# A change to a kernel

A Trainium2 kernel in raw Bass. Each change is traced through the code before it is run; then its result is given, and at the end why.

## The kernel

This version passes the check below. Parts that the changes do not touch are left out, as marked.

~~~python
from contextlib import ExitStack
import numpy as np
import concourse.bass as bass
from concourse import mybir
F32 = mybir.dt.float32
F16 = mybir.dt.float16
ALU = mybir.AluOpType
ACT = mybir.ActivationFunctionType
AX = mybir.AxisListType
P = 128
EPS = 1e-5
H = 16
VS = 32.0
EXP_SHIFT = 8 * 0.6931471805599453
VS16 = float(np.array([VS, VS], np.float16).view(np.float32)[0])
class Settle:
    def __init__(self, engine, sem):
        self.engine, self.sem, self.n = engine, sem, 0
    def __call__(self, ins):
        self.n += 1
        ins.then_inc(self.sem, 1)
        self.engine.wait_ge(self.sem, self.n)
def bc(ap, axis, shape):
    return ap.unsqueeze(axis).to_broadcast(shape)
def by_rows(region, a, n):
    return region[:, 0:a * n].rearrange("p (a n) -> p a n", a=a)
def perceiver_kernel(nc, d, out):
    _, N_TOK, D = d["x"].shape
    _, M, C = d["ctx_768"].shape
    NE = d["L0_ffn_Wg"].shape[1]
# ... lines 31 to 33 left out
    NT = M // P
    CH = 7
    NCH = NT // CH
    assert NT % CH == 0
    CW = CH * C
    MAXC = 448
    MAXB = 2
    CLEN = CH * P
    assert CLEN == MAXB * MAXC
    CB = C - P
    NF, NF1 = F0 // P, F1 // P
    with ExitStack() as ctx:
        def sb(name, shape, dt):
            return ctx.enter_context(nc.sbuf_tensor(name, shape, dt))
        def sem(name):
            return ctx.enter_context(nc.semaphore(name))
# ... lines 50 to 52 left out
        q_all = sb("q_all", [P, 5, H * P], F16)
        q_max, q_one, q_two = (q_all[:, n, :] for n in range(3))
        spare = q_all[:, 3:5, :].rearrange("p a b -> p (a b)")
        scratch = q_all[:, :, :].rearrange("p a b -> p (a b)").bitcast(F32)
# ... lines 57 to 66 left out
        v16 = sb("v16", [P, 2 * 8 * 130], F16)
        cp = wv16[:, 0:2, :].rearrange("p a n -> p (a n)").bitcast(F32).rearrange("p (k n) -> p k n", k=4)
        W = sb("W", [P, 15680], F32)
# ... lines 70 to 73 left out
        att = sb("att", [P, 1024], F32)
# ... lines 75 to 81 left out
        small = sb("small", [P, 400], F32)
        minus_half = sb("minus_half", [P, 1], F32)
        ps = ctx.enter_context(nc.psum_tensor("ps", [P, 8, 512], F32))
# ... lines 85 to 88 left out
        def dram(name, shape, dt=F16):
            return nc.dram_tensor(name, shape, dt, kind="Internal").ap()
        ld_x, ld_bias, ld_w, ld_w2, st_out = (sem(n) for n in ("ld_x", "ld_bias", "ld_w", "ld_w2", "st_out"))
        ld_exp0 = [sem(f"ld_exp0_{e}") for e in range(NE)]
# ... lines 93 to 98 left out
        st_hi, st_low = ([sem(f"st_{part}{n}") for n in range(3)] for part in ("hi", "low"))
        POOL_SPLITS = 4
        COLS_IN, TAIL_IN, GATE_IN = 6 * 16, 13 * 16, 15 * 16
        EARLY = 40
        PROJ_IN = (16, 4 * 16)
        WV_IN = (2 * 16, 4 * 16)
        REST_IN = (3 * 16, 4 * 16)
        dve_own, pool_own = sem("dve_own"), sem("pool_own")
        bk_made = sem("bk_made")
        constants, rows_blank, keys_const = sem("constants"), sem("rows_blank"), sem("keys_const")
# ... lines 109 to 121 left out
        values_summed, values_hi, values_hi_act, values_made = (
            sem(n) for n in ("values_summed", "values_hi", "values_hi_act", "values_made"))
        values0_summed, values0_out = sem("values0_summed"), sem("values0_out")
        sums_read = sem("sums_read")
        scored, exped, low_made, weighed, att_made = (
            sem(n) for n in ("scored", "exped", "low_made", "weighed", "att_made"))
        wo_turned, wo_in, att_parts = sem("wo_turned"), sem("wo_in"), sem("att_parts")
        low_placed = sem("low_placed")
        outT_made, outT_turned = sem("outT_made"), sem("outT_turned")
        tail_blank, cp_blank = sem("tail_blank"), sem("cp_blank")
        sa_centred, sa_exped, sa_turned, sa_copied = (
            sem(n) for n in ("sa_centred", "sa_exped", "sa_turned", "sa_copied"))
        step_pe, step_act, step_dve = sem("step_pe"), sem("step_act"), sem("step_dve")
        gate_in, gate_exped, gate_made, gate_pr = (sem(n) for n in ("gate_in", "gate_exped", "gate_made", "gate_pr"))
        x_made = sem("x_made")
        hid_summed, hid_made, hid_act, exp_summed, exp_added = (
            sem(n) for n in ("hid_summed", "hid_made", "hid_act", "exp_summed", "exp_added"))
        CL, row = {}, 0
        for name, n in (("L0_xattn_bq", 2), ("L0_xattn_bk", 2), ("L0_xattn_bv", 2), ("L0_xattn_b1", 4),
                        ("L0_attn_c_attn_b", 4), ("L0_ffn_b1", NE * F0 // P)):
            CL[name] = row
            row += n
        BR = {name: n for n, name in enumerate(("L0_xattn_b2", "L0_attn_c_attn_b", "L0_attn_c_proj_b",
                                                "L1_xattn_bo", "L0_ffn_bg"))}
        def col(name, i):
            return cols[:, CL[name] + i:CL[name] + i + 1]
        def row_select(name):
            return ident[0:8, BR[name]:BR[name] + 1].to_broadcast([8, P])
        class XA:
            pass
        L0, L1 = XA(), XA()
# ... lines 153 to 184 left out
        SECOND_SHIFT = 8
        L0.gw, L1.gw = 256, 512
        L1.vw, L1.per_bank = 2 * L1.dh + 2, 3
        QUERIES = (1, 2)
        W1_OFF, W2_OFF, CA_OFF = 7616, 8640, 9664
        FIRST = 4
        def half_of(t):
            return int(t >= FIRST)
        def wview(off, a, b):
            return W[:, off:off + a * b].rearrange("p (a b) -> p a b", a=a)
        def v_tile(n):
            w = 8 * L1.vw
            return v16[:, n % 2 * w:(n % 2 + 1) * w].rearrange("p (h c) -> p h c", h=8)
# ... lines 198 to 204 left out
        def heads_of(L, u):
            h = u // (L.hp // 2) * L.hp + u % (L.hp // 2)
            return h, h + L.apart
# ... lines 208 to 225 left out
        def turns_of1():
            turns = [("keys", 0, 0)]
            for b in range(L1.nB):
                if b + 1 < L1.nB:
                    turns.append(("keys", b + 1, 0))
                c, i = L1.blocks[b]
                turns += [("max", c, j) for j in heads_of(L1, i)]
            return turns
        TURNS = (turns_of0(), turns_of1())
        def pairs_of(L):
            pairs, before, last = [], [], {}
            for i, (kind, n, h) in enumerate(TURNS[L.n]):
                if L is L0:
                    pair = i % 4
                else:
                    pair = n % 2 if kind == "keys" else 2 + h % 2
                pairs.append(pair)
                before.append(last.get(pair))
                last[pair] = i
            return pairs, before
        (PAIR0, BEFORE0), (PAIR1, BEFORE1) = pairs_of(L0), pairs_of(L1)
        PAIR, BEFORE = (PAIR0, PAIR1), (BEFORE0, BEFORE1)
        def is_direct(L, h):
            return h // L.apart % 2 == 1
        def among(L, h):
            return h // (2 * L.apart) * L.apart + h % L.apart
        def by_kind(L, t):
            t = t.rearrange("p (a j k) -> p a j k", j=2, k=L.apart)
            return t[:, :, 0, :], t[:, :, 1, :]
        N_RED, N_COP, N_MRG, PREV = {}, {}, {}, {}
# ... lines 256 to 266 left out
        def n_max(L, c, h):
            place = 2 * (h % L.hp % L.apart if L is L0 else 0) + h // L.apart % 2
            return L.n * NCH * H + L.place[c, h // L.hp] * L.hp + place + 1
        def k_part(L, b, part):
            return L.k_parts[2 * ((L.k0 + b) % 3) + part]
        def part_stores(L, c, g=0):
            last = L.k0 + L.place[c, (g + 1) * (L.nI // L.ng) - 1]
            return [16 * ((last - n) // 3 + 1) for n in range(3)]
# ... lines 275 to 294 left out
        VPARTS = ((0, 2), (2, 4), (4, 6), (6, CH))
# ... lines 296 to 302 left out
        def s_bank(i):
            return ps[:, i % 3, :]
        def v_bank(i):
            return ps[:, 3 + i % 2, 0:L1.gw]
        def n_scored1(g, t, j):
            return 2 * NT + (g * NT + t) * 2 + j + 1
        def out_cols(h):
            o = (h % L1.per_bank) * L1.vw
            return ps[:, O1_BANK + h // L1.per_bank, o:o + L1.vw]
        def p_split(part, b, j):
            o = (2 * part + b) * 1024 + j * 512
            return p16_flat[:, o:o + 512]
# ... lines 315 to 318 left out
        EXPERT0 = 2 * (E0_STAGE, E0_VALUES, E0_KEYS, E0_PROBS)
        halves = [t[:, n * (M // 2):(n + 1) * (M // 2)].bitcast(F32) for n in range(2) for t in (ctxT_a_hi, ctxT_a_lo, ctxT_b)]
        EXPERT1 = [r[:, 0:3072] for r in halves] + [W[:, 0:3072], W[:, 3072:6144]]
        wa, wr = by_rows(W[:, 14336:14848], 2, D), by_rows(W[:, 14848:14864], 2, NE)
        sa_attT = scratch[:, 0:2 * P].rearrange("p (a q) -> p a q", a=2)
        ff_hT = scratch[:, 256:256 + 4 * P].rearrange("p (a q) -> p a q", a=4)
        q_half = scratch[:, 0:512].rearrange("p (j a q) -> p j a q", j=2, a=2)
        kT = scratch[:, 512:768].rearrange("p (a q) -> p a q", a=2)
        sa_prob = scratch[:, 768:768 + 2048].rearrange("p (s q) -> p s q", s=H)
        sa_probT = scratch[:, 2816:2816 + 2048].rearrange("p (s q) -> p s q", s=H)
        v_tok = att[:, 512:512 + D + 16]
        per_sum, sa_out = scratch[:, 0:512], scratch[:, 512:1024]
        def sa_slot(h):
            return h % 8 // 2 * 4 + h // 8 * 2 + h % 2
        wT = scratch[0:8, 4480:4480 + P]
        hT2 = [scratch[:, 1024 * n:1024 * (n + 1)].rearrange("p (f q) -> p f q", f=NF) for n in range(2)]
        attT1 = scratch[:, 0:1024].rearrange("p (a q) -> p a q", a=8)
        prob, mask = scratch[:, 0:128], scratch[:, 128:256]
        probT, va_rows = scratch[:, 256:384], scratch[0:1, 384:768]
        fuse = [scratch[:, 1024 * n:1024 * n + NF1 * P].rearrange("p (f q) -> p f q", f=NF1) for n in range(2)]
        sig = [scratch[:, 1024 * n + 512:1024 * n + 512 + NF1 * P] for n in range(2)]
        g_pr, g_w = small[:, 240:248], small[:, 248:256]
        PE_AT, PE_HID, PE_FFN, PE_Q, PE_K, PE_V, PE_SC, PE_SUM, PE_AV, PE_PR = range(1, 11)
        PE_WT, PE_B2, PE_WO, PE_VS, PE_VT, PE_VY = range(11, 17)
        A_K, A_VTOK, A_WT, A_VEXP, A_VT = range(1, 6)
        D_AT, D_HID, D_Q, D_PT, D_ATT, D_VCEN, D_VROWS = range(1, 8)
        def sync(sp):
            def load_blocks(s, region, src):
                a, n = src.shape[0] // P, src.shape[1]
                sp.dma_start(by_rows(region, a, n), src.rearrange("(a p) n -> p a n", p=P)).then_inc(s, 16)
            def load_split(s, region, src):
                n = src.shape[1]
                sp.dma_start(region[:, 0:n], src[0:P, :]).then_inc(s, 16)
                sp.dma_start(region[0:CB, n:2 * n], src[P:C, :]).then_inc(s, 16)
            ctx_dram = d["ctx_768"][0].rearrange("(p t) c -> p (t c)", p=P)
            def load_chunk(c):
                if c >= 3:
                    sp.wait_ge(ctx_hi_cast, c - 2)
                    sp.wait_ge(ctx_split, c - 2)
                sp.dma_start(ctx32[c % 3], ctx_dram[:, c * CW:(c + 1) * CW]).then_inc(ld_ctx[c % 3], 16)
            def store_keys(L, b):
                c, i = L.blocks[b]
                n = L.k0 + b
                rows, ks = slice(i * P, (i + 1) * P), slice(c * CLEN, (c + 1) * CLEN)
                sp.wait_ge(keys_hi, n + 1)
                sp.dma_start(L.dram[0][rows, ks], k_part(L, b, 0)).then_inc(st_hi[n % 3], 16)
                sp.wait_ge(keys_low, n + 1)
                sp.dma_start(L.dram[1][rows, ks], k_part(L, b, 1)).then_inc(st_low[n % 3], 16)
            def wait_stores(L, c, g=0):
                for n, value in enumerate(part_stores(L, c, g)):
                    sp.wait_ge(st_hi[n], value)
                    sp.wait_ge(st_low[n], value)
            def load_keys0(c):
                wait_stores(L0, c)
                if c >= 2:
                    sp.wait_ge(scored, 2 * (c - 1) * CH)
                for r, part in enumerate((0, 1, 0)):
                    src = L0.dram[part][:, c * CLEN:(c + 1) * CLEN].rearrange("(s p) k -> p s k", p=32)
                    sp.dma_start(KW0[c % 2][32 * r:32 * (r + 1), :, :], src).then_inc(ld_keys[c % 2], 16)
            def store_values(c):
                for u, own in enumerate((slice(0, 4 * VT0), slice(4 * VT0, VROW))):
                    sp.wait_ge(values0_out, 4 * c + 2 * u + 2)
                    sp.dma_start(values_dram[c, :, own], v_out[:, own]).then_inc(st_val[u], 16)
            def load_values0(c):
                for u in range(2):
                    sp.wait_ge(st_val[u], 16 * (c + 1))
                if c >= 2:
                    sp.wait_ge(weighed, (c - 1) * CH)
                sp.dma_start(v_in[c % 2], values_dram[c]).then_inc(ld_val[c % 2], 16)
# ... lines 388 to 445 left out
            for i in range(4):
                sp.dma_start(cp[32 * i:32 * i + 16, :, :], proj[i]).then_inc(ld_cp, 16)
            def load_expert0(e):
                load_blocks(ld_exp0[e], EXPERT0[e][0], d["L0_ffn_W1"][e])
                load_blocks(ld_exp0[e], EXPERT0[e][1], d["L0_ffn_W2"][e])
            for c in range(2, NCH):
                load_keys0(c)
                load_values0(c)
            sp.wait_ge(scored, 2 * NT)
            load_expert0(0)
            load_expert0(2)
            sp.wait_ge(weighed, NT)
            load_expert0(1)
            load_expert0(3)
            for e in range(4):
                sp.wait_ge(exp_summed, e + 1)
                load_expert0(e + 4)
            sp.wait_ge(exp_summed, 5)
            load_blocks(ld_w, L1.wq, d["L1_xattn_Wq"])
            load_split(ld_w, L1.wk, d["L1_xattn_Wk"])
            sp.wait_ge(q_projected, 3)
            sp.wait_ge(wk_made, 2)
            load_split(ld_wv, L1.wv, d["L1_xattn_Wv"])
            load_blocks(ld_w2, L1.wo, d["L1_xattn_Wo"])
            def load_part1(e, n):
                name = ("L1_ffn_kernel_gating_EDF", "L1_ffn_kernel_up_EDF", "L1_ffn_kernel_down_EFD")[n]
                load_blocks(ld_exp1[e], EXPERT1[e][:, 1024 * n:1024 * (n + 1)], d[name][e])
            def load_expert1(e):
                for n in range(3):
                    load_part1(e, n)
            for b in range(L1.nB):
                store_keys(L1, b)
# ... lines 478 to 504 left out
        def gpsimd(pool):
            settle = Settle(pool, pool_own)
            def rsqrt_var(k):
                rstd = small[:, 8:9]
                pool.wait_ge(ln_var, k + 1)
                pool.tensor_tensor(rstd, rstd, minus_half[:, :], ALU.pow).then_inc(ln_rstd, 1)
            def split_weights16(w, dst, n, low=None):
                top, rest = w[:, 0:n], w[0:CB, n:2 * n]
                settle(pool.tensor_scalar(top, top, VS, None, ALU.mult))
                settle(pool.tensor_copy(dst[:, 0, :], top))
                settle(pool.tensor_tensor(dst[:, 1, :], top, dst[:, 0, :], ALU.subtract))
                settle(pool.tensor_scalar(rest, rest, VS, None, ALU.mult))
                settle(pool.tensor_copy(dst[0:CB, 2, :], rest))
                settle(pool.tensor_tensor(dst[0:CB, 3, :], rest, dst[0:CB, 2, :], ALU.subtract))
                ins = pool.tensor_copy(dst[CB:P, 2, :], rest)
                if low is not None:
                    ins = pool.tensor_copy(low, dst[0:CB, 3, :])
                return ins
# ... lines 523 to 546 left out
            bk = CL["L0_xattn_bk"]
            pool.tensor_scalar(bk_scaled, cols[:, bk:bk + 2], VS, None, ALU.mult).then_inc(bk_made, 1)
            pool.wait_ge(bk_made, 1)
            for g in range(2):
# ... lines 551 to 588 left out
            rsqrt_var(2)
            pool.wait_ge(step_pe, PE_B2)
            pool.memset(q_two[CB:P, :].bitcast(F32), 0.0).then_inc(rows_blank, 1)
            pool.wait_ge(rows_blank, 2)
# ... lines 593 to 626 left out
        def tensor(pe):
            def mm(out_, lhsT, rhs, start, stop, **kw):
                return pe.matmul(out_, lhsT, rhs, start=start, stop=stop, **kw)
            def turn_xn(k, bank):
                pe.wait_ge(ln_xn, k + 1)
                pe.transpose(ps[:, bank, 0:P], xn[:, 0:P], ident[:, :])
                pe.transpose(ps[:, bank, P:2 * P], xn[:, P:2 * P], ident[:, :]).then_inc(ln_turned, 1)
            def project_q(L):
                wq = by_rows(L.wq, 2, L.inner)
                pe.wait_ge(ld_w, PROJ_IN[L.n])
                pe.wait_ge(ln_made, 1 if L is L0 else 4)
                for i in range(L.nI):
                    o = ps[:, 7, i * P:(i + 1) * P] if L is L0 else ps[:, 6 + i // 4, i % 4 * P:(i % 4 + 1) * P]
                    for a in range(2):
                        ins = mm(o, wq[:, a, i * P:(i + 1) * P], xnT[:, a, :], a == 0, a == 1)
                    if L is L0 or i == L.nI - 1:
                        ins.then_inc(q_projected, 1)
            def turn_ab(c, slot):
                c16 = ctx16[c % 4]
                hi, b = (ps[:, 2 * slot + n, :].bitcast(F16) for n in range(2))
                pe.wait_ge(ctx_split, c + 1)
                for t in range(CH):
                    pe.transpose(hi[:, t * P:(t + 1) * P], c16[:, t, 0:P], ident16[:, :])
                for t in range(CH):
                    s = slice(t * P, (t + 1) * P)
                    k = half_of(t)
                    pe.transpose(b[k * CB:(k + 1) * CB, s], c16[:, t, P:C], ident16[:, :])
                    ins = pe.transpose(b[(1 - k) * CB:(2 - k) * CB, s], c16[:, t, C + P:2 * C], ident16[:, :])
                ins.then_inc(ab_turned, 1)
            def turn_lo(c, slot):
                lo = ps[:, 2 * slot, :].bitcast(F16)
                for t in range(CH):
                    ins = pe.transpose(lo[:, t * P:(t + 1) * P], ctx16[c % 4][:, t, C:C + P], ident16[:, :])
                ins.then_inc(lo_turned, 1)
# ... lines 661 to 681 left out
            def value_products(o, k, wv_low, vs):
                ks = slice(k * P, (k + 1) * P)
                mm(o, ctxT_a_hi[:, ks], wv16[:, 0, vs], True, False)
                mm(o, ctxT_a_hi[:, ks], wv16[:, 1, vs], False, False)
                mm(o, ctxT_a_lo[:, ks], wv16[:, 0, vs], False, False)
                mm(o, ctxT_b[:, ks], wv16[:, 2, vs], False, False)
                return mm(o, ctxT_b[:, ks], wv_low[half_of(k % CH)][:, vs], False, True)
            def values0(c, u, slot):
                pe.wait_ge(wv_made, 1)
                a, b = VPARTS[u]
                for t in range(a, b):
                    k = c * CH + t
                    ins = value_products(ps[:, 2 * slot, (t - a) * L0.gw:(t - a + 1) * L0.gw], k, L0.wv_low,
                                         slice(0, L0.gw))
                ins.then_inc(values0_summed, 1)
            def score_pair(L, c, h, slots):
                b = L.place[c, h // L.hp]
                pe.wait_ge(keys_hi, L.k0 + b + 1)
                for n in range(MAXB):
                    for j in range(2):
                        rows, hj = slice(64 * j, 64 * (j + 1)), h + j * L.apart
                        ins = mm(ps[:, 2 * slots[j] + n, 0:MAXC], q_max[rows, hj * P:(hj + 1) * P],
                                 k_part(L, b, 0)[rows, n * MAXC:(n + 1) * MAXC], True, True)
                        if n == MAXB - 1:
                            ins.then_inc(max_scored, 1)
# ... lines 707 to 815 left out
            def attend1():
# ... lines 817 to 820 left out
                for g in range(2):
                    for t in range(NT + 1):
                        if t < NT:
# ... lines 824 to 833 left out
                            if i == FIRST:
                                pe.wait_ge(low_placed, 1)
                            value_products(v_bank(i), t, L1.wv_low, slice(g * L1.gw, (g + 1) * L1.gw)).then_inc(values_summed, 1)
                            if g == 0 and t == 0:
                                pe.wait_ge(q_placed, 2)
# ... lines 839 to 861 left out
            def add_causal(r):
                mm(ps[:, 4 + r, :], ident[:, :], bc(causal[:, :], 1, [P, 4, P]), True, False, skip_group_check=True)
# ... lines 864 to 928 left out
            def hidden0(e):
                b = e % 2
                w1 = by_rows(EXPERT0[e][0], 2, F0)
                pe.wait_ge(ld_exp0[e], 32)
                if e >= 2:
                    pe.wait_ge(hid_made, 2 * (e - 1))
                for k in range(NF // 4):
                    for j in range(4):
                        f = 4 * k + j
                        for a in range(2):
                            ins = mm(ps[:, 2 + 2 * b + k, j * P:(j + 1) * P], w1[:, a, f * P:(f + 1) * P], xnT[:, a, :],
                                     a == 0, a == 1)
                    ins.then_inc(hid_summed, 1)
            def down0(e):
                b = e % 2
                w2 = by_rows(EXPERT0[e][1], NF, D)
                pe.wait_ge(hid_made, 2 * (e + 1))
                if e >= 2:
                    pe.wait_ge(exp_added, e - 1)
                for f in range(NF):
                    ins = mm(ps[:, 6 + b, 0:D], hT2[b][:, f, :], w2[:, f, :], f == 0, f == NF - 1)
                ins.then_inc(exp_summed, 1)
            for e in range(NE + 1):
                if e < NE:
                    hidden0(e)
                if e == 0:
                    pe.wait_ge(gate_made, 1)
                    pe.transpose(ps[0:8, 0, 0:P], g_w, ident[:, :]).then_inc(step_pe, 1)
                if e == 1:
                    pe.wait_ge(step_act, A_WT)
                    mm(ps[:, 1, 0:D], wT, bias2, True, True).then_inc(step_pe, 1)
                if e:
                    down0(e - 1)
            turn_xn(3, 6)
            project_q(L1)
            attend1()
# ... lines 965 to 977 left out
            for a in range(4, 8):
                if a in (4, 7):
                    pe.wait_ge(wo_in, 2 if a == 4 else 3)
                ins = mm(ps[:, 4, 0:D], attT1[:, a, :], wo[:, a, :], False, a == 7)
            ins.then_inc(step_pe, 1)
# ... lines 983 to 1002 left out
            def hidden1(e):
                b = e % 2
                region = EXPERT1[e]
                pe.wait_ge(ld_exp1[e], 48)
                if e >= 2:
                    pe.wait_ge(hid_made, 2 * NE + e - 1)
                for o, w in ((ps[:, 2 + 2 * b, :], by_rows(region[:, 0:1024], 2, F1)),
                             (ps[:, 3 + 2 * b, :], by_rows(region[:, 1024:2048], 2, F1))):
                    for f in range(NF1):
                        for a in range(2):
                            ins = mm(o[:, f * P:(f + 1) * P], w[:, a, f * P:(f + 1) * P], xnT[:, a, :], a == 0, a == 1)
                    ins.then_inc(hid_summed, 1)
            def down1(e):
                b = e % 2
                wdn = by_rows(EXPERT1[e][:, 2048:3072], NF1, D)
                pe.wait_ge(hid_made, 2 * NE + e + 1)
                if e >= 2:
                    pe.wait_ge(exp_added, NE + e - 1)
                for f in range(NF1):
                    ins = mm(ps[:, 6 + b, 0:D], fuse[b][:, f, :], wdn[:, f, :], f == 0, f == NF1 - 1)
                ins.then_inc(exp_summed, 1)
            for e in range(NE + 1):
                if e < NE:
# ... lines 1026 to 1028 left out
        def scalar(act):
            def exp(out_, in_, scale=1.0):
                return act.activation(out_, in_, ACT.Exp, scale=scale)
            def copy_xnT(k, bank):
                act.wait_ge(ln_turned, k + 1)
                act.copy(xnT[:, :, :], ps[:, bank, 0:2 * P].rearrange("p (a b) -> p a b", a=2)).then_inc(ln_made, 1)
            def cast_chunk(c):
                act.wait_ge(ld_ctx[c % 3], 16 * (c // 3 + 1))
                if c >= 4:
                    act.wait_ge(lo_turned, c - 3)
                act.copy(ctx16[c % 4][:, :, 0:C],
                         ctx32[c % 3].rearrange("p (t c) -> p t c", t=CH)).then_inc(ctx_hi_cast, 1)
# ... lines 1041 to 1054 left out
            def copy_maxima(L, c, h, slot):
                banks = 2 if L is L0 else 3
                src = ps[:, 2 * slot:2 * slot + banks, 0:MAXC]
                act.wait_ge(max_scored, n_max(L, c, h if L is L0 else h + 1))
                if m := N_MRG.get((L.n, c, h)):
                    if m > 3:
                        act.wait_ge(max_merged, m - 3)
                    dst = L.copied[m % 3]
                else:
                    dst = L.running[:, among(L, h), :]
                act.copy(dst.rearrange("p (n k) -> p n k", n=banks), src).then_inc(max_copied, 1)
            def values0_copy(c, u, slot):
                a, b = VPARTS[u]
                src = ps[:, 2 * slot, :].rearrange("p (h c) -> p h c", c=L0.dh)
                dst = v_out[:, a * VT0:b * VT0].rearrange("p (h c) -> p h c", c=VW0)
                act.wait_ge(values0_summed, 4 * c + u + 1)
                if c:
                    act.wait_ge(st_val[u // 2], 16 * c)
                act.copy(dst[:, :, 0:L0.dh], src[:, 0:(b - a) * H, :]).then_inc(values0_out, 1)
            def first_pass(L):
                for i, (kind, n, h) in enumerate(TURNS[L.n]):
                    if kind == "ab":
# ... lines 1077 to 1079 left out
                        act.copy(ctxT_a_hi[:, n * CLEN:(n + 1) * CLEN],
                                 ps[:, i % 4 * 2, :].bitcast(F16)[:, 0:CLEN]).then_inc(hi_out, 1)
                    elif kind == "keys":
                        if L is L0 and n == 0:
# ... lines 1084 to 1091 left out
            def load_exp_table():
                exp(small[:, 10:11], minus_half[:, :])
            def attend0():
                first_pass(L0)
                load_exp_table()
                for t in range(NT):
                    for j in range(2):
                        n = 2 * t + j
                        act.wait_ge(scored, n + 1)
                        if t >= 2:
                            act.wait_ge(weighed, t - 1)
                        exp(p_whole[t % 2][:, j * 1024:(j + 1) * 1024].rearrange("p (b k) -> p b k", b=2),
                            ps[:, n % 3 * 2:n % 3 * 2 + 2, :], 1.0 / VS).then_inc(exped, 1)
# ... lines 1105 to 1126 left out
            def gate(k, second):
                act.wait_ge(gate_pr, 1 if k == 0 else 2)
                exp(g_pr, g_pr).then_inc(gate_exped, 1)
                if second:
                    act.wait_ge(gate_pr, 3)
                    exp(g_pr, g_pr).then_inc(gate_exped, 1)
# ... lines 1133 to 1136 left out
            copy_xnT(1, 0)
            act.wait_ge(step_pe, PE_K)
            for a in range(2):
                ins = act.activation(kT[:, a, :], ps[:, 3, a * P:(a + 1) * P], ACT.Identity,
                                     bias=col("L0_attn_c_attn_b", 2 + a))
            ins.then_inc(step_act, 1)
            act.wait_ge(step_pe, PE_V)
            act.copy(v_tok[:, 0:D], ps[:, 2, 0:D]).then_inc(step_act, 1)
            for r in range(4):
                act.wait_ge(sa_centred, r + 1)
                own = sa_prob[:, 4 * r:4 * (r + 1), :]
                exp(own, own).then_inc(sa_exped, 1)
                if r:
                    act.wait_ge(sa_turned, r)
                    act.copy(sa_probT[:, 4 * (r - 1):4 * r, :].rearrange("p n q -> p (n q)"), ps[:, r - 1, :]).then_inc(sa_copied, 1)
            copy_xnT(2, 0)
            gate(0, False)
            def gelu0(e):
                b = e % 2
                for k in range(NF // 4):
                    act.wait_ge(hid_summed, 2 * e + k + 1)
                    if e >= 2:
                        act.wait_ge(exp_summed, e - 1)
                    for j in range(4):
                        f = 4 * k + j
                        ins = act.activation(hT2[b][:, f, :], ps[:, 2 + 2 * b + k, j * P:(j + 1) * P],
                                             ACT.Gelu_apprx_tanh, bias=col("L0_ffn_b1", e * NF + f))
                    ins.then_inc(hid_made, 1)
            for e in range(NE):
                gelu0(e)
                if e == 0:
                    act.wait_ge(step_pe, PE_WT)
                    act.copy(wT, ps[0:8, 0, 0:P]).then_inc(step_act, 1)
            act.wait_ge(ld_w, PROJ_IN[1])
            act.wait_ge(rows_blank, 2)
            wk_b = L1.wk[0:CB, 1024:2048]
            act.activation(L1.wk16[:, 0, :], L1.wk[:, 0:1024], ACT.Copy, scale=VS)
            act.activation(L1.wk16[0:CB, 2, :], wk_b, ACT.Copy, scale=VS)
            act.activation(L1.wk16[CB:P, 2, :], wk_b, ACT.Copy, scale=VS).then_inc(wk_scaled, 1)
            copy_xnT(3, 6)
            act.wait_ge(q_projected, 3)
            act.wait_ge(rows_blank, 3)
            by_head = q_max.rearrange("p (b i j q) -> p b i j q", b=2, i=4, j=2)
            q4 = ps[:, 6:8, :].rearrange("p b (i q) -> p b i q", i=4)
            for j in range(2):
                rows = slice(64 * j, 64 * (j + 1))
                act.activation(by_head[rows, :, :, j, :], q4[rows], ACT.Copy, scale=0.125).then_inc(q_hi, 1)
            attend1()
            for n, (a, b, bank) in enumerate(((0, 4, 3), (4, 7, 0), (7, 8, 1))):
# ... lines 1186 to 1195 left out
            for e in range(NE):
                b = e % 2
                act.wait_ge(hid_summed, 2 * NE + 2 * e + 1)
                if e >= 2:
                    act.wait_ge(hid_made, 2 * NE + e - 1)
                act.activation(sig[b], ps[:, 2 + 2 * b, :], ACT.Silu).then_inc(hid_act, 1)
        def vector(dve):
            settle = Settle(dve, dve_own)
            def ts(out_, a, s1, s2, op0, op1=None):
                if op1 is None:
                    return dve.tensor_scalar(out_, a, s1, None, op0)
                return dve.tensor_scalar(out_, a, s1, s2, op0, op1)
            def tt(out_, a, b, op):
                return dve.tensor_tensor(out_, a, b, op)
            def layernorm(k):
                stats, mv, rstd = small[:, 0:6], small[:, 6:8], small[:, 8:9]
                settle(dve.bn_stats(stats, x[:, :]))
                settle(dve.bn_aggr(mv, stats))
                ts(rstd, mv[:, 1:2], EPS, None, ALU.add).then_inc(ln_var, 1)
                dve.wait_ge(ln_rstd, k + 1)
                ts(xn[:, :], x[:, :], mv[:, 0:1], rstd, ALU.subtract, ALU.mult).then_inc(ln_xn, 1)
            def residual(bank, value, n):
                dve.wait_ge(step_pe, value)
                tt(x[:, :], ps[:, bank, 0:D], x[:, :], ALU.add).then_inc(x_made, 1)
                dve.wait_ge(x_made, n)
            def split_chunk(c):
                whole = ctx32[c % 3].rearrange("p (t c) -> p t c", t=CH)
                dve.wait_ge(ld_ctx[c % 3], 16 * (c // 3 + 1))
                dve.wait_ge(ctx_hi_cast, c + 1)
                tt(ctx16[c % 4][:, :, C:2 * C], whole, ctx16[c % 4][:, :, 0:C], ALU.subtract).then_inc(ctx_split, 1)
            def keys_low_out(L, b, slot):
                n = L.k0 + b
# ... lines 1228 to 1239 left out
            def merge(L, c, h):
                m = N_MRG[L.n, c, h]
                dve.wait_ge(max_copied, N_COP[L.n, c, h])
                if before := N_MRG.get((L.n, PREV[L.n, c, h], h)):
                    dve.wait_ge(max_merged, before)
                own = L.running[:, among(L, h), :]
                tt(own, own, L.copied[m % 3], ALU.max).then_inc(max_merged, 1)
            def first_pass(L):
                turns, first_maxima = TURNS[L.n], maxima1(0)
                for i in range(len(turns) + 2):
                    kind, n, h = turns[i] if i < len(turns) else ("end", 0, 0)
                    if kind == "ab":
# ... lines 1252 to 1254 left out
                        dve.tensor_copy(ctxT_b[:, n * CLEN:(n + 1) * CLEN],
                                        ps[:, i % 4 * 2 + 1, :].bitcast(F16)[:, 0:CLEN]).then_inc(b_out, 1)
                    elif kind == "lo":
                        dve.wait_ge(lo_turned, n + 1)
                        dve.tensor_copy(ctxT_a_lo[:, n * CLEN:(n + 1) * CLEN],
                                        ps[:, i % 4 * 2, :].bitcast(F16)[:, 0:CLEN]).then_inc(lo_out, 1)
                        if n == 0:
                            place_q0()
# ... lines 1263 to 1281 left out
                if L is L0:
# ... lines 1283 to 1295 left out
                    dve.tensor_copy(shift_pair[:, 0:H], shift_hi)
                    tt(shift_pair[:, H:2 * H], mx_all, shift_hi, ALU.subtract).then_inc(shift_made, 1)
                    rows = L.shift_rows
                    dve.wait_ge(shift_turned, 1)
# ... lines 1300 to 1305 left out
            def maxima1(g):
# ... lines 1307 to 1330 left out
                dve.tensor_copy(shift_pair[:, own], hi16)
                tt(shift_pair[:, H + 8 * g:H + 8 * (g + 1)], mx, hi16, ALU.subtract).then_inc(shift_made, 1)
            def add_shifts(g, bank):
                rows, heads = L1.shift_rows, slice(8 * g, 8 * (g + 1))
                dve.wait_ge(shift_turned, 2 + g)
                dve.wait_ge(rows_blank, 3)
                tt(q_two[rows, g * 1024:(g + 1) * 1024].rearrange("p (h q) -> p h q", h=8),
                   bc(ps[rows, bank, 0:P], 1, [32, 8, P]), bc(by16[rows, heads], 2, [32, 8, P]),
                   ALU.mult).then_inc(rows_made, 1)
            def place_q0():
                dve.wait_ge(q_projected, 2)
                dve.wait_ge(cols_made, 1)
                for g in range(2):
                    settle(ts(qT[:, g, :], ps[:, 7, g * P:(g + 1) * P], col("L0_xattn_bq", g), 0.25, ALU.add, ALU.mult))
                    settle(dve.tensor_copy(q_part[:, g, :], qT[:, g, :]))
                    tt(q_rest[:, g, :], qT[:, g, :], q_part[:, g, :], ALU.subtract)
                    tt(q_max[:, g * 1024:(g + 1) * 1024].rearrange("p (h q) -> p h q", h=8),
                       bc(q_part[:, g, :], 1, [P, 8, P]), bc(head16[:, :], 2, [P, 8, P]), ALU.mult).then_inc(q_hi, 1)
            def split_values1(i):
                v4 = v_tile(i)
                vp = v_bank(i).rearrange("p (h c) -> p h c", h=8)
                if i % 2 == 0:
                    dve.wait_ge(values_summed, i + 1)
                    if i >= 2:
                        dve.wait_ge(weighed, NT + i - 1)
                    dve.tensor_copy(v4[:, :, 0:L1.dh], vp).then_inc(values_hi, 1)
                    dve.wait_ge(values_hi, i // 2 + 1)
                else:
                    dve.wait_ge(values_hi_act, i // 2 + 1)
                tt(v4[:, :, L1.dh + 2:L1.vw], vp, v4[:, :, 0:L1.dh], ALU.subtract).then_inc(values_made, 1)
            def normalise0():
                dve.wait_ge(weighed, NT)
                dve.tensor_copy(att[:, 512:1024], ps[:, O0_BANK, :]).then_inc(outT_made, 1)
                dve.wait_ge(outT_turned, 1)
                o = ps[:, T0_BANK, :].rearrange("p (h c) -> p h c", h=H)
                inv = small[:, 16:32]
                settle(ts(inv, o[:, :, L0.dh], VS, None, ALU.mult))
                settle(dve.reciprocal(inv, inv))
                tt(att[:, 0:D].rearrange("p (h c) -> p h c", h=H), o[:, :, 0:L0.dh], bc(inv, 2, [P, H, L0.dh]),
                   ALU.mult).then_inc(att_made, 1)
# ... lines 1371 to 1387 left out
            def divide1():
                inv = small[:, 224:232]
                dve.wait_ge(sums_read, 3)
                settle(dve.reciprocal(inv, inv))
                a = att[:, 0:L1.gw].rearrange("p (h c) -> p h c", h=8)
                tt(a, a, bc(inv, 2, [P, 8, L1.dh]), ALU.mult).then_inc(att_made, 1)
                dve.wait_ge(att_made, 2)
            def attend0():
                first_pass(L0)
                dve.wait_ge(values0_out, 4 * NCH)
                dve.memset(cp, 0.0).then_inc(cp_blank, 1)
                settle(dve.tensor_reduce(quarter, head16[:, :].rearrange("p (a j) -> p j a", j=2), AX.X, ALU.add))
                ts(quarter, quarter, 0.25, None, ALU.mult)
                dve.memset(ones32, 1.0)
                normalise0()
            def attend1():
                first_pass(L1)
                second_maxima = maxima1(1)
                for g in range(2):
                    for t in range(NT):
# ... lines 1408 to 1411 left out
                        for j in range(2):
                            dve.wait_ge(exped, n_scored1(g, t, j))
                            tt(p_split(1, t % 2, j), s_bank(2 * i + j), p_split(0, t % 2, j),
                               ALU.subtract).then_inc(low_made, 1)
                            next(second_maxima, None)
                        if i == NT + 3:
                            divide1()
                    normalise1(g)
            def gate(k, bank, second):
                mxe, tot, rank = small[:, 256:257], small[:, 257:258], small[:, 264:272]
                grid, eq = small[:, 272:336], small[:, 336:400]
                g3, q3 = (t.rearrange("p (e j) -> p e j", e=NE) for t in (grid, eq))
                logits = ps[:, bank, 0:NE]
                dve.wait_ge(gate_in, k + 1)
                settle(dve.tensor_reduce(mxe, logits, AX.X, ALU.max))
                ts(g_pr, logits, mxe, None, ALU.subtract).then_inc(gate_pr, 1)
                dve.wait_ge(gate_exped, k + 1)
                settle(dve.tensor_reduce(tot, g_pr, AX.X, ALU.add))
                settle(dve.reciprocal(tot, tot))
                settle(ts(g_pr, g_pr, tot, None, ALU.mult))
                pj, pe_ = bc(g_pr, 1, [P, NE, NE]), bc(g_pr, 2, [P, NE, NE])
                tt(g3, pj, pe_, ALU.is_gt)
                settle(tt(q3, pj, pe_, ALU.is_equal))
                settle(tt(q3, q3, lower[:, :, :], ALU.mult))
                settle(tt(g3, g3, q3, ALU.add))
                settle(dve.tensor_reduce(rank, g3, AX.X, ALU.add))
                last = ts(rank, rank, 1.5, None, ALU.is_lt)
                if second:
                    settle(dve.tensor_reduce(mxe, g_pr, AX.X, ALU.max))
                    ts(g_pr, g_pr, mxe, None, ALU.subtract).then_inc(gate_pr, 1)
                    dve.wait_ge(gate_exped, 3)
                else:
                    settle(last)
                settle(tt(g_w, g_pr, rank, ALU.mult))
                settle(dve.tensor_reduce(tot, g_w, AX.X, ALU.add))
                if not second:
                    settle(ts(tot, tot, 1e-6, None, ALU.add))
                settle(dve.reciprocal(tot, tot))
                ts(g_w, g_w, tot, None, ALU.mult).then_inc(gate_made, 1)
                dve.wait_ge(gate_made, k + 1)
            def add_expert(e, first):
                b = e % 2
                dve.wait_ge(exp_summed, first + e + 1)
                dve.scalar_tensor_tensor(out=x[:, :], in0=ps[:, 6 + b, 0:D], scalar=g_w[:, e:e + 1], in1=x[:, :],
                                         op0=ALU.mult, op1=ALU.add).then_inc(exp_added, 1)
                dve.wait_ge(exp_added, first + e + 1)
            dve.memset(col_in, 0.0).then_inc(col_blank, 1)
            dve.wait_ge(constants, 1)
            dve.tensor_copy(ident16[:, :], ident[:, :]).then_inc(ident16_made, 1)
            dve.tensor_reduce(by16[:, :], ident[:, :].rearrange("p (a h) -> p h a", h=H), AX.X, ALU.add)
            dve.wait_ge(ld_x, 16)
            layernorm(0)
            split_chunk(0)
            split_chunk(1)
            attend0()
            dve.wait_ge(step_pe, PE_AT)
            ts(sa_attT[:, 0, :], ps[:, 0, 0:P], col("L0_xattn_bv", 0), None, ALU.add)
            ts(sa_attT[:, 1, :], ps[:, 0, P:2 * P], col("L0_xattn_bv", 1), None, ALU.add).then_inc(step_dve, 1)
            dve.wait_ge(step_pe, PE_HID)
            for f in range(4):
# ... lines 1472 to 1480 left out
                             quarter[:, j:j + 1], ALU.add, ALU.mult)
            ins.then_inc(step_dve, 1)
            mx = small[:, 16:32]
            dve.wait_ge(step_pe, PE_SC)
            for r in range(4):
                scores = ps[:, 4 + r, :].rearrange("p (n q) -> p n q", n=4)
                own = mx[:, 4 * r:4 * (r + 1)]
                settle(dve.tensor_reduce(own, scores, AX.X, ALU.max))
                tt(sa_prob[:, 4 * r:4 * (r + 1), :], scores, bc(own, 2, [P, 4, P]), ALU.subtract).then_inc(sa_centred, 1)
            dve.wait_ge(sa_turned, 4)
            dve.tensor_copy(sa_probT[:, 12:16, :].rearrange("p n q -> p (n q)"), ps[:, 3, :]).then_inc(step_dve, 1)
            dve.wait_ge(step_pe, PE_SUM)
            settle(dve.reciprocal(per_sum, ps[:, 4, :]))
            dve.wait_ge(step_pe, PE_AV)
            tt(sa_out, ps[:, 5, :], per_sum, ALU.mult).then_inc(step_dve, 1)
            residual(6, PE_PR, 2)
            layernorm(2)
            gate(0, 1, False)
            residual(1, PE_B2, 3)
            for e in range(NE):
                add_expert(e, 0)
            layernorm(3)
            wk_a, wk_b = L1.wk[:, 0:1024], L1.wk[0:CB, 1024:2048]
            dve.wait_ge(ld_w, PROJ_IN[1])
            dve.wait_ge(wk_scaled, 1)
            dve.scalar_tensor_tensor(out=L1.wk16[:, 1, :], in0=wk_a, scalar=VS, in1=L1.wk16[:, 0, :],
                                     op0=ALU.mult, op1=ALU.subtract)
            for k in range(2):
                ins = dve.scalar_tensor_tensor(out=L1.wk16[k * CB:(k + 1) * CB, 3, :], in0=wk_b, scalar=VS,
                                               in1=L1.wk16[0:CB, 2, :], op0=ALU.mult, op1=ALU.subtract)
            ins.then_inc(wk_made, 1)
            dve.wait_ge(q_hi, 4)
            hi, low = (t.rearrange("p (b i j q) -> p b i j q", b=2, i=4, j=2) for t in (q_max, q_two))
            q4 = ps[:, 6:8, :].rearrange("p b (i q) -> p b i q", i=4)
            for j in range(2):
                rows = slice(64 * j, 64 * (j + 1))
                dve.scalar_tensor_tensor(out=low[0:CB, :, :, j, :], in0=q4[rows], scalar=0.125, in1=hi[rows, :, :, j, :],
                                         op0=ALU.mult, op1=ALU.subtract).then_inc(q_low, 1)
            attend1()
            wsum = small[:, 20:22]
# ... lines 1521 to 1527 left out
            settle(dve.tensor_reduce(tmx, ps[:, 1, 0:P], AX.X, ALU.max))
            ts(prob, ps[:, 1, 0:P], tmx, 1.0 / 16, ALU.subtract, ALU.mult).then_inc(step_dve, 1)
            dve.wait_ge(step_act, A_VEXP)
            settle(dve.tensor_reduce(ttot, prob, AX.X, ALU.add))
# ... lines 1532 to 1539 left out
            settle(dve.reciprocal(spr, spr))
            ts(prob, prob, spr, None, ALU.mult).then_inc(step_dve, 1)
            residual(3, PE_VY, 5)
            layernorm(5)
            gate(1, 1, True)
            for e in range(NE):
                b = e % 2
                dve.wait_ge(hid_act, e + 1)
                dve.wait_ge(hid_summed, 2 * NE + 2 * e + 2)
                if e >= 2:
                    dve.wait_ge(exp_summed, NE + e - 1)
                tt(fuse[b].rearrange("p f q -> p (f q)"), ps[:, 3 + 2 * b, :], sig[b], ALU.mult).then_inc(hid_made, 1)
                if e:
                    add_expert(e - 1, NE)
# ... lines 1554 to 1560 left out
_OUTS = [((1, 128, 256), "float32")]
def kernel(**inputs):
# ... lines 1563 to 1568 left out
    for name in inputs:
        a = _np.ascontiguousarray(inputs[name])
        arrays[f"in_{name}_dram"] = a
        args[name] = nc.dram_tensor(f"in_{name}_dram", a.shape, _mybir.dt.from_np(a.dtype), kind="ExternalInput").ap()
    shape, dtype = _OUTS[0]
    out = nc.dram_tensor("out_0_dram", shape, _mybir.dt.from_np(_np.dtype(dtype)), kind="ExternalOutput").ap()
# ... lines 1575 to 1578 left out
~~~

## The check

Each version is built for the chip and then run in the instruction-level simulator with its race detector on. The run must end, and the outputs must be finite and agree with the reference within bounds. A version can fail by a data race, a semaphore race, a deadlock, NaN or inf, wrong values, a read of memory that it has not written, or a refusal by the build. The simulator fills memory that was never written with NaN and refuses most reads of bytes that still belong to an earlier tile.

## Change 1, to the kernel above

~~~diff
--- before.py
+++ after.py
@@ -134,6 +134,7 @@
         step_pe, step_act, step_dve = sem("step_pe"), sem("step_act"), sem("step_dve")
         gate_in, gate_exped, gate_made, gate_pr = (sem(n) for n in ("gate_in", "gate_exped", "gate_made", "gate_pr"))
         x_made = sem("x_made")
+        w2_cast, w2_split, h_split = (sem(n) for n in ("w2_cast", "w2_split", "h_split"))
         hid_summed, hid_made, hid_act, exp_summed, exp_added = (
             sem(n) for n in ("hid_summed", "hid_made", "hid_act", "exp_summed", "exp_added"))
         CL, row = {}, 0
@@ -331,6 +332,13 @@
         def sa_slot(h):
             return h % 8 // 2 * 4 + h // 8 * 2 + h % 2
         wT = scratch[0:8, 4480:4480 + P]
+        WS = 32.0
+        w2_parts = [[W[:, o:o + 1024].bitcast(F16).rearrange("p (f n) -> p f n", f=NF) for o in homes]
+                    for homes in ((7616, 8640), (9664, 6144))]
+        h_parts = [[t.rearrange("p (f q) -> p f q", f=NF) for t in homes]
+                   for homes in ((v16[:, 0:1024], v16[:, 1024:2048]),
+                                 (W[:, 10688:11200].bitcast(F16), att[:, 0:512].bitcast(F16)))]
+        g_s = small[:, 224:232]
         hT2 = [scratch[:, 1024 * n:1024 * (n + 1)].rearrange("p (f q) -> p f q", f=NF) for n in range(2)]
         attT1 = scratch[:, 0:1024].rearrange("p (a q) -> p a q", a=8)
         prob, mask = scratch[:, 0:128], scratch[:, 128:256]
@@ -458,8 +466,10 @@
             load_expert0(1)
             load_expert0(3)
             for e in range(4):
-                sp.wait_ge(exp_summed, e + 1)
-                load_expert0(e + 4)
+                sp.wait_ge(hid_summed, 2 * (e + 1))
+                load_blocks(ld_exp0[e + 4], EXPERT0[e + 4][0], d["L0_ffn_W1"][e + 4])
+                sp.wait_ge(w2_split, e + 1)
+                load_blocks(ld_exp0[e + 4], EXPERT0[e + 4][1], d["L0_ffn_W2"][e + 4])
             sp.wait_ge(exp_summed, 5)
             load_blocks(ld_w, L1.wq, d["L1_xattn_Wq"])
             load_split(ld_w, L1.wk, d["L1_xattn_Wk"])
@@ -941,12 +951,17 @@
                     ins.then_inc(hid_summed, 1)
             def down0(e):
                 b = e % 2
-                w2 = by_rows(EXPERT0[e][1], NF, D)
-                pe.wait_ge(hid_made, 2 * (e + 1))
+                (hi, low), (w_hi, w_low) = h_parts[b], w2_parts[b]
+                o = ps[:, 6 + b, 0:D]
+                pe.wait_ge(w2_split, e + 1)
                 if e >= 2:
                     pe.wait_ge(exp_added, e - 1)
                 for f in range(NF):
-                    ins = mm(ps[:, 6 + b, 0:D], hT2[b][:, f, :], w2[:, f, :], f == 0, f == NF - 1)
+                    if f % 4 == 0:
+                        pe.wait_ge(h_split, 2 * e + f // 4 + 1)
+                    mm(o, hi[:, f, :], w_hi[:, f, :], f == 0, False)
+                    mm(o, hi[:, f, :], w_low[:, f, :], False, False)
+                    ins = mm(o, low[:, f, :], w_hi[:, f, :], False, f == NF - 1)
                 ins.then_inc(exp_summed, 1)
             for e in range(NE + 1):
                 if e < NE:
@@ -1149,6 +1164,13 @@
                 if r:
                     act.wait_ge(sa_turned, r)
                     act.copy(sa_probT[:, 4 * (r - 1):4 * r, :].rearrange("p n q -> p (n q)"), ps[:, r - 1, :]).then_inc(sa_copied, 1)
+            def cast_w2(e):
+                act.wait_ge(ld_exp0[e], 32)
+                if e >= 2:
+                    act.wait_ge(exp_summed, e - 1)
+                act.activation(w2_parts[e % 2][0], by_rows(EXPERT0[e][1], NF, D), ACT.Copy, scale=WS).then_inc(w2_cast, 1)
+            cast_w2(0)
+            cast_w2(1)
             copy_xnT(2, 0)
             gate(0, False)
             def gelu0(e):
@@ -1156,7 +1178,7 @@
                 for k in range(NF // 4):
                     act.wait_ge(hid_summed, 2 * e + k + 1)
                     if e >= 2:
-                        act.wait_ge(exp_summed, e - 1)
+                        act.wait_ge(h_split, 2 * (e - 2) + k + 1)
                     for j in range(4):
                         f = 4 * k + j
                         ins = act.activation(hT2[b][:, f, :], ps[:, 2 + 2 * b + k, j * P:(j + 1) * P],
@@ -1167,6 +1189,8 @@
                 if e == 0:
                     act.wait_ge(step_pe, PE_WT)
                     act.copy(wT, ps[0:8, 0, 0:P]).then_inc(step_act, 1)
+                elif e + 1 < NE:
+                    cast_w2(e + 1)
             act.wait_ge(ld_w, PROJ_IN[1])
             act.wait_ge(rows_blank, 2)
             wk_b = L1.wk[0:CB, 1024:2048]
@@ -1451,8 +1475,9 @@
                 dve.wait_ge(gate_made, k + 1)
             def add_expert(e, first):
                 b = e % 2
+                g = g_w if first else g_s
                 dve.wait_ge(exp_summed, first + e + 1)
-                dve.scalar_tensor_tensor(out=x[:, :], in0=ps[:, 6 + b, 0:D], scalar=g_w[:, e:e + 1], in1=x[:, :],
+                dve.scalar_tensor_tensor(out=x[:, :], in0=ps[:, 6 + b, 0:D], scalar=g[:, e:e + 1], in1=x[:, :],
                                          op0=ALU.mult, op1=ALU.add).then_inc(exp_added, 1)
                 dve.wait_ge(exp_added, first + e + 1)
             dve.memset(col_in, 0.0).then_inc(col_blank, 1)
@@ -1493,12 +1518,34 @@
             settle(dve.reciprocal(per_sum, ps[:, 4, :]))
             dve.wait_ge(step_pe, PE_AV)
             tt(sa_out, ps[:, 5, :], per_sum, ALU.mult).then_inc(step_dve, 1)
+            def split_w2(e):
+                hi, low = w2_parts[e % 2]
+                dve.wait_ge(w2_cast, e + 1)
+                dve.scalar_tensor_tensor(out=low, in0=by_rows(EXPERT0[e][1], NF, D), scalar=WS, in1=hi, op0=ALU.mult,
+                                         op1=ALU.subtract).then_inc(w2_split, 1)
+            def split_hidden(e, k):
+                own = slice(4 * k, 4 * (k + 1))
+                hi, low = (t[:, own, :] for t in h_parts[e % 2])
+                dve.wait_ge(hid_made, 2 * e + k + 1)
+                if e >= 2:
+                    dve.wait_ge(exp_summed, e - 1)
+                settle(dve.tensor_copy(hi, hT2[e % 2][:, own, :]))
+                tt(low, hT2[e % 2][:, own, :], hi, ALU.subtract).then_inc(h_split, 1)
+            split_w2(0)
             residual(6, PE_PR, 2)
             layernorm(2)
             gate(0, 1, False)
-            residual(1, PE_B2, 3)
+            ts(g_s, g_w, 1.0 / WS, None, ALU.mult)
             for e in range(NE):
-                add_expert(e, 0)
+                for k in range(2):
+                    split_hidden(e, k)
+                if e + 1 < NE:
+                    split_w2(e + 1)
+                if e == 1:
+                    residual(1, PE_B2, 3)
+                if e:
+                    add_expert(e - 1, 0)
+            add_expert(NE - 1, 0)
             layernorm(3)
             wk_a, wk_b = L1.wk[:, 0:1024], L1.wk[0:CB, 1024:2048]
             dve.wait_ge(ld_w, PROJ_IN[1])
~~~

### Trace

1. The diff, hunk by hunk.
 - Semaphores `w2_cast`, `w2_split`, `h_split` are added.
 - Views are added: `w2_parts` in W at 7616, 8640 (even experts) and 9664, 6144 (odd); `h_parts` in `v16[:, 0:2048]` (even) and `W[:, 10688:11200]`, `att[:, 0:512]` (odd); `g_s` in `small[:, 224:232]`.
 - Sync: the load of expert e+4 is split; its W1 waits `hid_summed`, its W2 waits `w2_split`.
 - PE: `down0` makes three fp16 products per block in banks 6 and 7.
 - ACT: `cast_w2` is added; the wait in `gelu0` becomes `h_split`.
 - DVE: `add_expert` takes `g_s`; `split_w2` and `split_hidden` are added; `residual(1, PE_B2, 3)` moves into the loop.

2. Shapes. `bias2`, the 8 experts and the `k_parts` do not matter here. F0 is 1024 if each `hT2` slab holds NF = 8 blocks of 128 (the slab is 1024 columns). `W[:, o:o+1024].bitcast(F16)` is 2048 elements, 8 by 256, which matches `by_rows(EXPERT0[e][1], NF, D)`. `v16[:, 0:1024]` and `W[:, 10688:11200]` as fp16 are 8 by 128. All end inside their tensors: 2048 of 2080, and 11200 of 15680. The operands of `activation`, `scalar_tensor_tensor` and `matmul` are SBUF, with PSUM only as matmul output, so they are legal.

3. Does `cast_w2(0)` overwrite W1 while PE reads it? The region 7616 is `W1_OFF`, 8640 is `W2_OFF`, and 9664 is `CA_OFF`. A c_attn weight of 256 by 768 takes 2*768 = 1536 columns, 9664 to 11200. ACT has already executed `act.wait_ge(step_pe, PE_V)`, which follows PE_HID, PE_FFN, PE_Q and PE_K, so both casts come after those reads. `split_w2(0)` comes after the DVE wait for PE_AV. The odd `h_parts` half at 10688 lies inside the c_attn area and is written later still.

4. The area 6144 to 7168 lies above `EXPERT1`'s `W[:, 3072:6144]` and below `W1_OFF`. `E0_KEYS` and its companions are defined in left-out lines, so overlap with an expert's load cannot be settled there. No printed line shows one.

5. First trips. PE runs `hidden0(0)`, the gate transpose, `hidden0(1)`, the B2 product, then `down0(0)`. That last one waits `w2_split` 1 and `h_split` 1, 2. ACT gives `w2_cast` 1 before `copy_xnT(2, 0)`; DVE gives `w2_split` 1 before `residual(6, PE_PR, 2)`. `gelu0(0)` gives `hid_made` 1 and 2, and DVE splits both halves. `exp_summed` reaches 1.

6. Can DVE and ACT lock on expert 2? After `gelu0(1)`, `cast_w2(2)` waits `exp_summed` 1 and `ld_exp0[2]` 32. DVE in trip 1 runs `split_hidden(1, k)`, needing `hid_made` 3 and 4, then `split_w2(2)`, needing `w2_cast` 3. `down0(0)` needs only `h_split` 2, issued in trip 0, so the cast is free to run. Then `residual(1, PE_B2, 3)` waits a product that PE issues before `down0(0)`, and `add_expert(0, 0)` follows. `down0(2)` waits `exp_added` 1, given there. No cycle.

7. Middle trip, e = 4. `cast_w2(4)` waits `ld_exp0[4]` 32. Sync loads its W1 at `hid_summed` 2 and its W2 at `w2_split` 1, both long met. `cast_w2(4)` waits `exp_summed` 3, from `down0(2)`, the previous reader of the even pair. `split_w2(4)` follows it through `w2_cast` 5. Last trip, e = 7: `cast_w2(7)` waits `exp_summed` 6; the DVE loop ends with `add_expert(6, 0)` and then `add_expert(7, 0)`, waiting `exp_summed` 7 and 8. Counts agree.

8. Are the released load regions really free? W2 is read by ACT's cast and then by DVE's split; `w2_split` e+1 comes after both. W1 is read only by `hidden0(e)`, whose last increment makes `hid_summed` 2(e+1). The old `exp_summed` wait is no longer needed for W2, since `down0` now reads the copies. The later `sp.wait_ge(exp_summed, 5)` still covers expert 4's region.

9. Slot reuse of `hT2` and `h_parts`. `gelu0(2)` for k = 0 waits `h_split` 1, k = 1 waits 2: exactly the half it overwrites. `split_hidden(2, k)` waits `exp_summed` 1, so `down0(0)` has finished reading the even `h_parts`. The low subtraction follows a `settle` on the copy.

10. PSUM. `residual(1, ...)` now reads bank 1 later. The experts use banks 2 to 5 and 6 to 7, and bank 1 gets no printed write before `layernorm(3)`. Bank 6 is read by `residual(6, PE_PR, 2)` before any `h_split`, hence before `down0(0)`. In `down0` only the first of 24 products has start set, and the bank holds no other group.

11. `g_s` is written without `settle`. Several settled DVE instructions stand between it and `add_expert(0, 0)`, the first of them in `split_hidden(0, 0)`. The Trainium skill's Vector engine page says one intervening DVE op removes the measured stale read. `divide1` reuses 224:232 only in `attend1`, after the last use.

12. Values. Scale 32 on W2 is undone by `1.0 / WS` in `g_s`; layer 1 calls `add_expert(e - 1, NE)` with first nonzero and keeps `g_w`. The dropped low-by-low term is near 2^-22 relative, so precision holds.

13. Does `v16` hold constants earlier? `v_tile` leaves two columns per head, `L1.dh` to `L1.dh + 2`, that `split_values1` never writes. `split_hidden` overwrites many of those columns in tiles 0 and 1. Were the fill before or during the experts, it would be destroyed or race. The fill is in left-out lines, possibly after a later layernorm wait in gpsimd, so it stays open.

14. Does ACT's `wk16` write after `gelu0(7)` meet `down0(7)` reading the copies? Its home is left out too, and its ACT part waits only `ld_w` and `rows_blank`. This also stays open.

15. No printed line gives a fault: counts, order, shapes and scale all close. The riskiest new access is `split_hidden` writing `v16`. Its reuse against PE is closed by `dve.wait_ge(exp_summed, e - 1)`, while its constant columns rest on unseen lines. The forecast is a pass, with a data race over a borrowed home as the main alternative.

Verdict before the run: it passes the check (chance of passing: 64 in 100).

### Result

The version passed the check. It also gave the right result on a Trainium2 chip.

## Why change 1 passed

A near version failed with a data race:

~~~text
RaceCondition: Single-core race (core 0)
WRITE(q_all) without proper synchronization with prior op READ(q_all) which is DVE instruction #363, but this WRITE is only synchronized with DVE instructions through #360.
Prior Instruction I-22860 : DVE TensorTensor wait:S[dve_own]>=39 out=[dt.float16@q_all_set+5120:[[10240, 128], [1, 512]]] in=[dt.float32@q_all_set:[[5120, 128], [1, 512]], dt.float16@q_all_set+4096:[[10240, 128], [1, 512]]] op=AluOpType.subtract  update:S[h_split]++1
Current Instruction I-1514 :  PL Memset wait:S[step_pe]>=12 out=[dt.float32@q_all_set+329728:[[5120, 64], [1, 1024]]] mode=Const constant=0  update:S[rows_blank]++1
~~~

From that version to this one:

~~~diff
--- before.py
+++ after.py
@@ -336,6 +336,7 @@
         w2_parts = [[W[:, o:o + 1024].bitcast(F16).rearrange("p (f n) -> p f n", f=NF) for o in homes]
                     for homes in ((7616, 8640), (9664, 6144))]
-        h_parts = [[scratch[:, o:o + 512].bitcast(F16).rearrange("p (f q) -> p f q", f=NF)
-                    for o in (2048 + 1024 * n, 2560 + 1024 * n)] for n in range(2)]
+        h_parts = [[t.rearrange("p (f q) -> p f q", f=NF) for t in homes]
+                   for homes in ((v16[:, 0:1024], v16[:, 1024:2048]),
+                                 (W[:, 10688:11200].bitcast(F16), att[:, 0:512].bitcast(F16)))]
         g_s = small[:, 224:232]
         hT2 = [scratch[:, 1024 * n:1024 * (n + 1)].rearrange("p (f q) -> p f q", f=NF) for n in range(2)]
~~~

The risky point is the home of the even `h_parts`, written by `split_hidden` and read by `down0`. Pool runs `pool.wait_ge(step_pe, PE_B2)` and then `pool.memset(q_two[CB:P, :].bitcast(F32), 0.0)`. PE issues the B2 product before `down0(0)`, so that wait covers neither the splits nor `down0`.

The near version put the even halves in `scratch` columns 2048 to 3072. Seen as fp32, `q_two` is exactly those columns. The message fits: its subtract reads hi at fp16 element 4096, which is fp32 column 2048. The memset starts at 329728 = 64*5120 + 2048, covering 1024 columns on 64 partitions, and waits `step_pe` 12. It is ordered only through DVE #360, while the read is #363. It would likely also clear operands that PE still needs; not run.

The passing version keeps the memset and its wait. The deciding lines are `((v16[:, 0:1024], v16[:, 1024:2048]),` and the odd pair in `W` and `att`: none of these bytes are in `q_all`. `hT2` uses columns 0 to 2047 and stays clear of `q_two`. The rule, from the message, is that a write must be ordered after every earlier read of its bytes. A DVE read that PE had not waited for before it issued the product whose increment Pool waits on is not covered by that increment.

The trace in hindsight. The forecast was right. Step 15 picked the right access, but its closing line, `dve.wait_ge(exp_summed, e - 1)`, guards reuse against PE. No step compared the new homes with Pool's memset of `q_two`, which is the real risk.

Step 2, "with PSUM only as matmul output", is false: the changed `add_expert` reads `in0=ps[:, 6 + b, 0:D]` and `gelu0`'s `activation` reads `ps`; VectorE and ScalarE may read PSUM, so its conclusion that they are legal still stands. Step 6, "needs only `h_split` 2", is false: `down0(0)` also waits `w2_split` 1, as step 5 says. Step 10, "bank 1 gets no printed write before `layernorm(3)`", is false: the printed B2 product writes `ps[:, 1, 0:D]`; no later printed write there precedes `layernorm(3)`.

Steps 4, 13 and 14 rested on left-out lines, and step 3's 768 columns on a shape not printed. The simulator found no fault at these places in this run; the left-out lines remain unseen.

To carry over. When a change moves intermediates into borrowed memory, list every engine's later clears of those bytes, and check that the semaphore value each clear waits for is ordered after the last new read, as with the `q_two` memset.
